# A change to a kernel

A Trainium2 kernel in raw Bass. Each change is traced through the code before it is run; then its result is given, and at the end why.

## The inputs

The reference program's inputs, by name, type and shape:

~~~text
L0_attn_a_x: float32 [8, 512, 128]
L0_attn_a_time_maa_x: float32 [128]
L0_attn_a_time_maa_w: float32 [128]
L0_attn_a_time_maa_k: float32 [128]
L0_attn_a_time_maa_v: float32 [128]
L0_attn_a_time_maa_r: float32 [128]
L0_attn_a_time_maa_g: float32 [128]
L0_attn_a_time_maa_w1: float32 [128, 160]
L0_attn_a_time_maa_w2: float32 [5, 32, 128]
L0_attn_a_time_decay: float32 [128]
L0_attn_a_time_decay_w1: float32 [128, 64]
L0_attn_a_time_decay_w2: float32 [64, 128]
L0_attn_a_time_faaaa: float32 [16, 8]
L0_attn_a_W_r: float32 [128, 128]
L0_attn_a_W_k: float32 [128, 128]
L0_attn_a_W_v: float32 [128, 128]
L0_attn_a_W_g: float32 [128, 128]
L0_attn_a_W_o: float32 [128, 128]
L0_attn_a_ln_gamma: float32 [128]
L0_attn_a_ln_beta: float32 [128]
L0_attn_b_Wq: float32 [128, 128]
L0_attn_b_Wk: float32 [128, 128]
L0_attn_b_Wv: float32 [128, 128]
L0_attn_b_Wo: float32 [128, 128]
L0_attn_b_Wqp: float32 [128, 128]
L0_attn_b_Wkp: float32 [128, 128]
L0_attn_b_lambda_raw: float32 [16]
L0_ffn_router_w: float32 [8, 128]
L0_ffn_w1: float32 [8, 256, 128]
L0_ffn_w2: float32 [8, 128, 256]
~~~

## The kernel

This version passes the check below. Parts that the changes do not touch are left out, as marked.

~~~python
from contextlib import ExitStack
import numpy as np
import concourse.bass as bass
from concourse import mybir
ALU = mybir.AluOpType
ACT = mybir.ActivationFunctionType
F32 = mybir.dt.float32
F32R = mybir.dt.float32r
BF16 = mybir.dt.bfloat16
AX_X = mybir.AxisListType.X
P = 128
NB = 8
T = 512
TC = T // P
NT = NB * TC
C = 128
H = 16
HD = C // H
NE = 8
# ... lines 20 to 23 left out
HC = 2
LN_EPS = 1e-5
GN_EPS = 1e-5 * 8 ** 2
LOWEST = -3e38
EXPERT_SHAPES = dict(router=[P, NE], w1=[P, NE * HC * P], w2=[P, NE * HC * C])
def constants():
    rows = np.arange(P)
# ... lines 31 to 44 left out
        "codes": np.tile(np.arange(NE, 0, -1, dtype=np.float32), (P, TC)),
# ... lines 46 to 53 left out
        row = 32 * n if n < 4 else 0
# ... lines 55 to 84 left out
    def wait(self, engine):
        engine.wait_ge(self.landed, self.full)
class Rows:
    def __init__(self, nc, ctx):
        def sb(name, shape):
            return ctx.enter_context(nc.sbuf_tensor(name, shape, F32))
        self.x, self.ident = sb("x_rows", [P, NT * C]), sb("identity", [P, P])
        self.minus_half, self.codes = sb("minus_half", [P, TC]), sb("expert_codes", [P, TC * NE])
# ... lines 93 to 97 left out
    x, ident, codes, sel = rows.x, rows.ident, rows.codes, aps["selections"]
    with nc.Block() as block:
        @block.sync
        def _(sp):
            sp.dma_start(x[:, 0:EARLY], aps["x"][:, 0:EARLY]).then_inc(rows.loaded, 16)
            sp.dma_start(ident[:], aps["ident"]).then_inc(rows.loaded, 16)
            mixing.load(sp, aps["rwkv_weights"], aps["columns"], sel[:, 0:64 + 3 * P], sel[:, 64 + 3 * P:64 + 7 * P])
            sp.dma_start(x[:, EARLY:], aps["x"][:, EARLY:]).then_inc(rows.rest_loaded, 16)
            sp.dma_start(codes[:], aps["codes"]).then_inc(rows.rest_loaded, 16)
            experts.load(sp, aps["router"], aps["w1"], aps["w2"])
            attention.load(sp, aps["attn_weights"], sel[:, 64 + 2 * P:64 + 3 * P], sel[:, 64 + 7 * P:64 + 8 * P],
                           aps["lambda_raw"])
        @block.vector
        def _(v):
            v.wait_ge(rows.loaded, 32)
            nc.vector.memset(rows.minus_half[:], -0.5).then_inc(rows.started, 1)
        @block.gpsimd
        def _(pool):
            pool.wait_ge(rows.started, 1)
# ... lines 117 to 119 left out
class Steps:
    def __init__(self, engine, order, call, each):
        self.engine, self.order, self.start, self.each, self.n = engine, order, call * each, each, 0
    def __call__(self, instruction):
        self.n += 1
        instruction.then_inc(self.order, 1)
        self.engine.wait_ge(self.order, self.start + self.n)
    def done(self):
        assert self.n == self.each
# ... lines 129 to 131 left out
        self.stats = sb("stats", [P, TC, 6])
        self.sums = sb("sums", [P, TC, 3])
        self.gap = sb("gap", [P, TC])
# ... lines 135 to 143 left out
        self.normed = sem("normed")
    def on_vector(self, v, b, wait_free=None):
        self.statistics(v, b)
        self.scale(v, b, wait_free)
    def statistics(self, v, b):
        nc, step = self.nc, Steps(v, self.order, b, 3)
        for t in range(TC):
            last = nc.vector.bn_stats(self.stats[:, t, :], self.x[:, bass.ds(b * T + t * P, P)])
        step(last)
        even, odd = self.stats[:, :, 0:3], self.stats[:, :, 3:6]
        nc.vector.tensor_tensor(self.sums[:], even, odd, ALU.add)
        step(nc.vector.tensor_tensor(self.gap[:], even[:, :, 1], odd[:, :, 1], ALU.subtract))
        nc.vector.tensor_scalar(self.mean[:], self.sums[:, :, 1], 0.5, None, ALU.mult)
        nc.vector.scalar_tensor_tensor(self.gap_square[:], self.gap[:], 0.25, self.gap[:], ALU.mult, ALU.mult)
        step(nc.vector.tensor_scalar(self.inner[:], self.sums[:, :, 2], 1.0 / C, LN_EPS, ALU.mult, ALU.add))
        nc.vector.tensor_tensor(self.var_eps[:], self.inner[:], self.gap_square[:],
                                ALU.add).then_inc(self.variance_ready, 1)
        step.done()
    def scale(self, v, b, wait_free=None):
        nc = self.nc
        v.wait_ge(self.rstd_ready, b + 1)
        if wait_free is not None:
            v.wait_ge(*wait_free)
        for t in range(TC):
            last = nc.vector.tensor_scalar(self.xn[:, t * P:(t + 1) * P], self.x[:, bass.ds(b * T + t * P, P)],
                                           self.mean[:, t:t + 1], self.rstd[:, t:t + 1], ALU.subtract, ALU.mult)
        last.then_inc(self.normed, 1)
    def on_pool(self, pool, b):
        pool.wait_ge(self.variance_ready, b + 1)
        self.nc.gpsimd.tensor_tensor(self.rstd[:], self.var_eps[:], self.minus_half[:, 0:TC],
                                     ALU.pow).then_inc(self.rstd_ready, 1)
def rwkv_phase(nc, x, ident, minus_half, rest_loaded, started, loads):
# ... lines 176 to 180 left out
    with ExitStack() as ctx:
        def sb(name, shape, dt=F32):
            return ctx.enter_context(nc.sbuf_tensor(f"rwkv_{name}", shape, dt))
        def ps(name, shape=(P, T), dt=F32):
            return ctx.enter_context(nc.psum_tensor(f"rwkv_{name}", list(shape), dt))
        def sem(name):
            return ctx.enter_context(nc.semaphore(f"rwkv_{name}"))
        W_LORA1, W_LORA2, W_DECAY1, W_DECAY2 = 0, 160, 800, 864
        W_K, W_VA, W_VB, W_R, W_G, W_O, W_ALL = 992, 1120, 1248, 1376, 1504, 1632, 1760
# ... lines 190 to 194 left out
        norm = Norm(nc, sb, sem, x, minus_half, started)
        xT = sb("xT", [P, T + 1])
# ... lines 197 to 211 left out
        gate = sb("gate", [P, 2, T])
# ... lines 213 to 223 left out
        ps_t, ps_v, ps_y, ps_s = ps("ps_t"), ps("ps_v"), ps("ps_y"), ps("ps_s")
# ... lines 225 to 250 left out
        added = sem("added")
        block = ctx.enter_context(nc.Block())
        @block.tensor
        def _(pe):
            mm = nc.tensor.matmul
            loads.wait(pe)
            pe.wait_ge(prepared, 1)
            def turn(b):
                pe.wait_ge(norm.normed, b + 1)
                for t in range(TC):
                    last = nc.tensor.transpose(ps_t[:, t * P:(t + 1) * P], norm.xn[:, t * P:(t + 1) * P], ident[:])
                last.then_inc(turned, 1)
# ... lines 263 to 278 left out
            def term(b, s, f, first):
# ... lines 280 to 283 left out
                rows = slice(0, 32) if f == 4 else slice(0, P)
# ... lines 285 to 356 left out
            def chunk(b, s, first=False, late=False, last=False):
                spread_v(b, s, 0, first)
                for n in range(J):
                    if not first and n < 2:
                        tail(b - 1, n)
                    if not last:
                        front(b + 1, 1 - s, n)
                    if not first and n == 0:
                        sum_k(b - 1, 1, False)
                    if not first and n >= 2:
                        tail(b - 1, n)
                    if n + 1 < J:
                        spread_v(b, s, n + 1, first)
                    if n == 5:
                        sum_k(b, 0, first)
                        sum_ruk(b, first)
# ... lines 373 to 385 left out
        def _(act):
            fn = nc.scalar.activation
            loads.wait(act)
            def wait(semaphore, value):
                act.wait_ge(semaphore, value)
# ... lines 391 to 434 left out
            def chunk(b, s, first=False, late=False, last=False):
                for n in range(J):
                    if not last:
                        front(b + 1, 1 - s, n)
                    if not first:
                        tail(b - 1, n)
# ... lines 441 to 452 left out
        def _(pool):
            tt = nc.gpsimd.tensor_tensor
            def front(b, s, slot, first=False):
                if 2 <= slot < 7:
                    f = slot - 2
                    pool.wait_ge(mixed_ready, b * 5 + f + 1)
                    if not (first and f < 2):
                        done = {0: -1, 1: 0, 2: 3, 3: 5, 4: 7}[f]
                        pool.wait_ge(prod_done, b * PROD + done)
                    tt(xf[:, (f + s) % 2, :], mixed[:, (f + s) % 2, :], xT[:, 1:T + 1], ALU.add).then_inc(xf_ready, 1)
            def weigh(b, s, n, first):
                pool.wait_ge(state_ready, b * J + n + 1)
                if not first:
                    pool.wait_ge(sum_done, b * 2 - 1 if n < 4 else b * 2)
                tt(rs[:, n, :], recept[:, s, :], state[:, n, 0:T], ALU.mult).then_inc(rs_ready, 1)
            def chunk(b, s, first=False, late=False, last=False):
                for n in range(J):
                    weigh(b, s, n, first)
                    if not last:
                        front(b + 1, 1 - s, n)
                    if n == 5 and not (late or last):
                        norm.on_pool(pool, b + 2)
# ... lines 475 to 486 left out
        def _(v):
            tt, ts, stt = nc.vector.tensor_tensor, nc.vector.tensor_scalar, nc.vector.scalar_tensor_tensor
# ... lines 489 to 517 left out
            def tail(b, s, slot):
# ... lines 519 to 535 left out
                if slot == 5:
                    v.wait_ge(s_done, b * 4 + 4)
                    v.wait_ge(y_order, o + 6)
                    rows = x[:, bass.ds(b * T, T)]
# ... lines 540 to 552 left out
            def chunk(b, s, first=False, late=False, last=False):
                for n in range(J):
                    advance(b, s, n, first)
                    if n == 1:
                        if not first:
                            v.wait_ge(s_done, b * 4 - 3)
                        stt(ruk[:], recept[:, s, :], col[:, U:U + 1], key[:, s, :], ALU.mult,
                            ALU.mult).then_inc(ruk_ready, 1)
                    scan(b, s, n, first)
                    if not first and n < 2:
                        tail(b - 1, 1 - s, n)
                    if not last:
                        front(b + 1, 1 - s, n)
                    if not first and n >= 2:
                        tail(b - 1, 1 - s, n)
                    if n == 4 and not (late or last):
                        norm.statistics(v, b + 2)
                    if n == 7 and not (late or last):
                        norm.scale(v, b + 2)
# ... lines 572 to 584 left out
def attention_phase(nc, x, ident, minus_half, started, loads):
# ... lines 586 to 590 left out
    WIDTH = [2 * P, 2 * P, 3 * P, 4 * P]
    GROUPS = ((0, 1), (2,), (3,))
    NG = len(GROUPS)
    PLACE = {0: (0, 4 * P), 1: (4 * P, 3 * P), 3: (7 * P, P), 2: (8 * P, 2 * P)}
# ... lines 595 to 600 left out
    ORDERS = {
# ... lines 602 to 612 left out
    def turn_of(kind, b, name):
        place = ORDERS[kind].index(name)
        if kind in ("start", "start1", "start2"):
# ... lines 616 to 618 left out
        if kind in ("mid", "late"):
# ... lines 620 to 622 left out
    with ExitStack() as ctx:
        def sb(name, shape, dt=F32):
            return ctx.enter_context(nc.sbuf_tensor(f"attn_{name}", shape, dt))
        def ps(name, shape, dt=F32):
            return ctx.enter_context(nc.psum_tensor(f"attn_{name}", list(shape), dt))
        def sem(name):
            return ctx.enter_context(nc.semaphore(f"attn_{name}"))
        scratch = [[nc.dram_tensor(f"attn_scratch{s}{side}", (6, HD, H, T), F32, kind="Internal").ap()
                    for side in range(2)] for s in range(2)]
        w, mean_head, mask_f32, col = loads.tiles
        W_Q, W_K, W_QP, W_KP, W_V, W_O = (n * P for n in range(6))
        mask = sb("mask", [P, P], BF16)
        ident_b = sb("ident_b", [P, P], BF16)
        norm = Norm(nc, sb, sem, x, minus_half, started)
        xT = sb("xT", [P, T])
        value = [sb(f"value{s}", [P, 3, T]) for s in range(2)]
# ... lines 639 to 650 left out
        ps_h = [ps(f"ps_h{s}", [P, 2 * T]) for s in range(2)]
# ... lines 652 to 677 left out
        block = ctx.enter_context(nc.Block())
# ... lines 679 to 691 left out
        def _(sp):
# ... lines 693 to 717 left out
        def _(pe):
            mm = nc.tensor.matmul
# ... lines 720 to 725 left out
            def front(kind, b, name):
# ... lines 727 to 739 left out
                else:
                    at = {"q": W_Q, "k": W_K, "qp": W_QP, "kp": W_KP}[name]
                    last = mm(ps_f[:], w[:, at:at + P], xT[:], start=True, stop=True)
                last.then_inc(f_done, 1)
            def scores_for_maximum(b, q, n, first):
# ... lines 745 to 749 left out
                for place, t in enumerate(GROUPS[n % NG]):
                    at, width = place * 2 * P, WIDTH[t]
# ... lines 752 to 764 left out
            def scores(b, q, p, piece, first):
# ... lines 766 to 775 left out
                if piece < 2:
                    h = 2 * p + piece
                    for j in (0, 1, 3):
                        at, width = PLACE[j]
                        last = tile(out[:, at:at + width], h, j)
                else:
                    for h in (2 * p, 2 * p + 1):
                        at = (h % 2) * 2 * P
                        last = tile(out[:, at:at + 2 * P], h, 2)
                last.then_inc(h_done, 1)
            def weigh_values(b, s, g, first, tiles):
# ... lines 787 to 790 left out
                for j in tiles:
                    at, width = PLACE[j]
# ... lines 793 to 858 left out
            def body(kind, b, s):
                for q in range(2):
                    for p in range(4):
                        for piece in range(3):
                            scores(b, q, p, piece, kind == "first" and q == 0)
                            if not (kind == "last" and q == 1):
                                at = 2 * (3 * p + piece)
# ... lines 866 to 888 left out
        def _(act):
            fn = nc.scalar.activation
# ... lines 891 to 962 left out
            def turned_copy(kind, b):
                act.wait_ge(f_done, turn_of(kind, b, "FT") + 1)
                fn(oT[:], ps_f[:], ACT.Copy).then_inc(f_free, 1)
# ... lines 966 to 1019 left out
        def _(pool):
            tt = nc.gpsimd.tensor_tensor
            def zero_above(b, g, q, p):
                wait_apart(pool, exp_done, (b * 2 + q) * PIECES + 3 * p + 3, pool_passed)
                for j in range(TC):
                    at = PLACE[j][0]
# ... lines 1026 to 1029 left out
            def squares(b):
                for s in range(2):
                    pool.wait_ge(dve_feature, b * NV + 5 + s)
                    tt(tmp[s][:], amp[s][:], amp[s][:], ALU.mult).then_inc(pool_feature, 1)
            def products(b):
                for s in range(2):
                    pool.wait_ge(act_feature, b * NA + 8 + 2 * s)
                    pool.wait_ge(dve_feature, b * NV + 7 + s)
                    for n in (1, 2):
                        tt(value[s][:, n, :], value[s][:, n, :], amp[s][:], ALU.mult).then_inc(pool_feature, 1)
            def lows(b):
                for s in range(2):
                    pool.wait_ge(dve_feature, b * NV + 9 + s)
                    tt(parts[s][:, 3:6, :], value[s][:], parts[s][:, 0:3, :].bitcast(F32), ALU.subtract).then_inc(pool_feature, 1)
# ... lines 1044 to 1074 left out
        def _(v):
            tt, ts, stt = nc.vector.tensor_tensor, nc.vector.tensor_scalar, nc.vector.scalar_tensor_tensor
            norm.on_vector(v, 0)
            loads.wait(v)
# ... lines 1079 to 1082 left out
            ts(col[:, 0:1], col[:, 1:2], LAMBDA_MAX, None, ALU.mult)
            nc.vector.tensor_copy(mask[:], mask_f32[:])
            nc.vector.tensor_copy(ident_b[:], ident[:]).then_inc(prepared, 1)
            v.wait_ge(prepared, 1)
            def front(kind, b, step, first=False):
                got = lambda other: turn_of(kind, b - 2, other) + 1
                if step == "norm":
                    norm.on_vector(v, b)
                if step == "size":
                    for s, name in enumerate(("q", "k")):
                        v.wait_ge(f_free, got(name))
                        stt(tmp[s][:], value[s][:, 0, :], -1.0, value[s][:, 0, :], ALU.mult, ALU.max).then_inc(dve_feature, 1)
                if step == "phase":
                    for s in range(2):
                        v.wait_ge(act_feature, b * NA + 3 + s)
                        stt(value[s][:, 1, :], value[s][:, 2, :], -1.0, value[s][:, 2, :], ALU.mult, ALU.max).then_inc(dve_feature, 1)
                if step == "softplus":
                    for s in range(2):
                        v.wait_ge(act_feature, b * NA + 5 + s)
                        stt(amp[s][:], value[s][:, 0, :], 0.0, tmp[s][:], ALU.max, ALU.add).then_inc(dve_feature, 1)
                if step == "amplitude":
                    for s in range(2):
                        v.wait_ge(act_feature, b * NA + 13 + s)
                        if s == 0:
                            stt(amp[s][:], amp[s][:], col[:, 0:1], tmp[s][:], ALU.mult, ALU.mult).then_inc(dve_feature, 1)
                        else:
                            tt(amp[s][:], amp[s][:], tmp[s][:], ALU.mult).then_inc(dve_feature, 1)
                if step == "high":
                    for s in range(2):
# ... lines 1112 to 1114 left out
                        nc.vector.tensor_copy(parts[s][:, 0:3, :], value[s][:]).then_inc(dve_feature, 1)
            def take_maxima(b, q, n):
                u, h = b * 2 + q, n // NG
                v.wait_ge(g_done, u * UH * NG + n + 1)
                for place, t in enumerate(GROUPS[n % NG]):
                    at = place * 2 * P
                    last = nc.vector.tensor_reduce(maxima[:, t, h:h + 1], ps_g[n % 2][:, at:at + (t + 1) * P], AX_X,
                                                   ALU.max)
                last.then_inc(g_free, 1)
            def low_maxima(name, u):
                half = int(name.endswith("b"))
                v.wait_ge(neg_max_high, u * 2 + half + 1)
                stt(neg_max[half][:, 1, :], ps_f[0:4, :], -1.0, neg_max[half][:, 0, :].bitcast(F32), ALU.mult,
                    ALU.subtract).then_inc(f_free, 1)
            def normalise(kind, b, name, g, count):
                v.wait_ge(f_done, turn_of(kind, b, name) + 1)
                rows = ps_f[:].rearrange("p (n c) -> p n c", c=32)
                nc.vector.reciprocal(inv[:], rows[:, :, HD]).then_inc(inv_ready, 1)
                v.wait_ge(inv_ready, count + 1)
                tt(o_norm[:, :, 4 * g * HD:4 * (g + 1) * HD].rearrange("p t (h d) -> p t h d", d=HD),
                   rows[:, :, 0:HD].rearrange("p (t h) d -> p t h d", t=TC),
                   inv[:].rearrange("p (t h) -> p t h", t=TC).unsqueeze(3).broadcast_to([P, TC, 4, HD]),
                   ALU.mult).then_inc(f_free, 1)
            def add_output(kind, b, of):
                v.wait_ge(f_done, turn_of(kind, b, "FW") + 1)
                rows = x[:, bass.ds(of * T, T)]
                tt(rows, rows, ps_f[:], ALU.add).then_inc(f_free, 1)
            def between(kind, b, here):
# ... lines 1143 to 1148 left out
                if here == (0, 1, 1) and not last:
                    front(kind, b + 1, "high")
                if here == (0, 1, 1) and not first:
                    normalise(kind, b, "E3", 3, b * 4 - 1)
                if here == (0, 1, 2) and ahead:
                    norm.statistics(v, b + 2)
# ... lines 1155 to 1158 left out
                if here == (0, 3, 0) and ahead:
                    norm.scale(v, b + 2)
# ... lines 1161 to 1170 left out
                if here == (1, 2, 1) and ahead:
                    front(kind, b + 2, "phase")
                if here == (1, 3, 0) and ahead:
                    front(kind, b + 2, "softplus")
                if here == (1, 3, 1):
                    normalise(kind, b, "E2", 2, b * 4 + 2)
            def body(kind, b):
                for q in range(2):
                    for p in range(4):
                        for piece in range(3):
                            if not (kind == "last" and q == 1):
                                at = 2 * (3 * p + piece)
                                for n in (at, at + 1):
                                    take_maxima(b + q, 1 - q, n)
                            between(kind, b, (q, p, piece))
            for step in ("size", "phase", "softplus", "amplitude", "high"):
                front("start", 0, step, first=True)
            for step in ("norm", "size", "phase", "softplus"):
                front("start1", 1, step)
            for n in range(UH * NG):
                take_maxima(0, 0, n)
                if n == 5 * NG - 1:
                    low_maxima("M0a", 0)
            body("first", 0)
            with v.Fori(0, NB - 3) as i:
                body("mid", i + 1)
            body("late", NB - 2)
            body("last", NB - 1)
            normalise("end", 0, "E3", 3, NB * 4 - 1)
# ... lines 1200 to 1205 stand in the diff
        def ps(name, shape=(P, 512), dt=F32):
# ... lines 1207 to 1404 stand in the diff
        rows = Rows(nc, ctx)
        with ExitStack() as until_experts:
            experts = Loaded(nc, until_experts, "experts_in", **EXPERT_SHAPES)
            with ExitStack() as until_mixing:
                mixing = Loaded(nc, until_mixing, "mixing_in", w=[P, 1760], columns=[P, 10], sums=[P, 64 + 3 * P],
                                spread=[P, 4 * P])
                load(nc, aps, rows, mixing, experts, attention)
                rwkv_phase(nc, rows.x, rows.ident, rows.minus_half, rows.rest_loaded, rows.started, mixing)
            moe_phase(nc, "moe0", rows, experts)
        attention_phase(nc, rows.x, rows.ident, rows.minus_half, rows.started, attention)
        experts = Loaded(nc, ctx, "experts_again", **EXPERT_SHAPES)
        moe_phase(nc, "moe1", rows, experts, (aps["router"], aps["w1"], aps["w2"]))
        stored = ctx.enter_context(nc.semaphore("stored"))
        with nc.Block() as block:
            @block.sync
            def _(sp):
                sp.dma_start(out, rows.x[:]).then_inc(stored, 16)
                sp.wait_ge(stored, 16)
def kernel(**inputs):
    import concourse.bacc as bacc
    from concourse.bass_utils import run_bass_kernel_spmd
    nc = bacc.Bacc("TRN2", target_bir_lowering=False, num_devices=1)
    arrays = layout(inputs)
    aps = {n: nc.dram_tensor(f"in_{n}", a.shape, F32, kind="ExternalInput").ap() for n, a in arrays.items()}
    out = nc.dram_tensor("out_rows", (P, NT * C), F32, kind="ExternalOutput").ap()
    program(nc, aps, out)
    got = run_bass_kernel_spmd(nc, [{f"in_{n}": a for n, a in arrays.items()}], core_ids=[0])
    rows = got.results[0]["out_rows"]
    return rows.reshape(P, NT, C).transpose(1, 0, 2).reshape(NB, T, C)
~~~

## The check

Each version is built for the chip and then run in the instruction-level simulator with its race detector on. The run must end, and the outputs must be finite and agree with the reference within bounds. A version can fail by a data race, a semaphore race, a deadlock, NaN or inf, wrong values, a read of memory that it has not written, or a refusal by the build. The simulator fills memory that was never written with NaN and refuses most reads of bytes that still belong to an earlier tile. The race detector takes semaphore waits and drains, with what follows from them, as order. Queue order serves between TensorE's matmuls and transposes, except in the row-tile case below; on another engine it does not order a compute instruction's write after an earlier compute instruction's read, whatever the distance. It also counts as data races, when nothing orders them, two engines on one PSUM bank and 32-partition quadrant, reads included; two matmuls from different row tiles of one tiling mode into one bank and quadrant; and two Pool instructions in which different Q7 cores both read or both write the same 16 partitions, the cores being counted from each operand's start partition. A wait on an engine's compute instruction covers its earlier compute instructions. Most reads of SBUF or PSUM bytes last written under another tensor's name are refused, padding included.

## Change 1, to the kernel above

~~~diff
--- before.py
+++ after.py
@@ -1200,6 +1200,27 @@
             add_output("end", 0, NB - 1)
 def moe_phase(nc, phase, rows, loads, sources=None):
     x, ident, minus_half, codes, started = rows.x, rows.ident, rows.minus_half, rows.codes, rows.started
+    HT = HC * T
+    GATE_STEPS = 15
+    WHEN = {
+        1: dict(stats=(0, 0), scale=(0, 0), turn=(0, 1), copies=(0, 1), route=(0, 2), gates=[(0, 2 + n) for n in range(5)],
+                fold=(0, 7)),
+        2: dict(stats=(0, 1), scale=(0, 2), turn=(0, 3), copies=(0, 4), route=(1, 0), gates=[(1, n) for n in range(5)],
+                fold=(1, 5)),
+        3: dict(stats=(1, 0), scale=(1, 1), turn=(1, 2), copies=(1, 3), route=(1, 6),
+                gates=[(1, 6), (1, 7), (2, 0), (2, 1), (2, 2)], fold=(2, 3)),
+    }
+    for later in range(4, NB):
+        c = later - 2
+        WHEN[later] = dict(stats=(c, 0), scale=(c, 1), turn=(c, 2), copies=(c, 3), route=(c, 4),
+                           gates=[(c, 5), (c, 6), (c, 7), (c + 1, 0), (c + 1, 1)], fold=(c + 1, 2))
+    OUT_SLOT, ADD_SLOT = 5, 6
+    def due(stage, b, e):
+        return [c for c in WHEN if WHEN[c][stage] == (b, e)]
+    def gates_due(b, e):
+        return [(c, n) for c in WHEN for n, place in enumerate(WHEN[c]["gates"]) if place == (b, e)]
+    def pool_halves(g):
+        return (g + 1) // 2
     with ExitStack() as ctx:
         def sb(name, shape, dt=F32):
             return ctx.enter_context(nc.sbuf_tensor(f"{phase}_{name}", shape, dt))
@@ -1207,198 +1228,340 @@
             return ctx.enter_context(nc.psum_tensor(f"{phase}_{name}", list(shape), dt))
         def sem(name):
             return ctx.enter_context(nc.semaphore(f"{phase}_{name}"))
+        scratch = [nc.dram_tensor(f"{phase}_gates{s}", (NE * TC, P), F32, kind="Internal").ap() for s in range(2)]
         router, w1_cols, w2_cols = loads.tiles
         w1_high = sb("w1_high", [P, NE * HC * P], F32R)
         w1_low = sb("w1_low", [P, NE * HC * P], F32R)
+        w2_high = sb("w2_high", [P, NE * HC * C], F32R)
+        w2_low = sb("w2_low", [P, NE * HC * C], F32R)
         norm = Norm(nc, sb, sem, x, minus_half, started)
-        xT = sb("xT", [P, 2, T])
-        x_high = sb("x_high", [P, 2, T], F32R)
-        x_low = sb("x_low", [P, 2, T], F32R)
+        xT = sb("xT", [P, T])
+        x_high = sb("x_high", [P, 3, T], F32R)
+        x_low = sb("x_low", [P, 3, T], F32R)
         logits = sb("logits", [P, TC, NE])
         code = sb("code", [P, TC, NE])
         first = sb("first", [P, TC, NE])
         second = sb("second", [P, TC, NE])
         rest = sb("rest", [P, TC, NE])
         top = sb("top", [P, 4, TC])
-        share = sb("share", [P, 4, TC])
-        gate = sb("gate", [P, 2, TC, NE])
-        hidden = sb("hidden", [P, 2, HC, T])
+        gap = sb("gap_of_two", [P, TC])
+        tanh_gap = sb("tanh_gap", [P, TC])
+        share = sb("share", [P, 2, TC])
+        gate = sb("gate", [P, NE, TC])
+        gate_rows = sb("gate_rows", [NE * TC, P])
+        gate_all = sb("gate_all", [P, 2, NE, T])
+        hidden = sb("hidden", [P, 2, HT])
+        hidden_high = sb("hidden_high", [P, 2, HT], F32R)
+        hidden_low = sb("hidden_low", [P, 2, HT], F32R)
+        gated = sb("gated", [P, 2, T])
+        total = sb("total", [P, 2, T])
         ps_t = ps("ps_t")
-        ps_logits = ps("ps_logits")
-        ps_h = [[ps(f"ps_h{s}{k}") for k in range(HC)] for s in range(2)]
+        ps_r = ps("ps_r")
+        ps_h = [ps(f"ps_h{s}", (P, HT)) for s in range(2)]
         ps_y = [ps(f"ps_y{s}") for s in range(2)]
-        weights_split = sem("weights_split")
-        weight_high = sem("weight_high")
+        w1_rounded, w1_split = sem("w1_rounded"), sem("w1_split")
+        w2_rounded, w2_split = sem("w2_rounded"), sem("w2_split")
+        transposed = sem("transposed")
+        x_high_ready, x_low_ready = sem("x_high_ready"), sem("x_low_ready")
+        logits_done = sem("logits_done")
         gate_order = sem("gate_order")
-        gate_ready = sem("gate_ready")
-        transposed = sem("transposed")
-        high_ready = sem("high_ready")
-        low_ready = sem("low_ready")
-        logits_done = sem("logits_done")
-        gap_ready = sem("gap_ready")
-        exp_ready = sem("exp_ready")
-        hidden_done = sem("hidden_done")
+        tanh_ready = sem("tanh_ready")
+        second_ready = sem("second_ready")
+        gate_turned = sem("gate_turned")
+        gate_rows_ready = sem("gate_rows_ready")
+        gate_kept = sem("gate_kept")
+        gate_landed = [sem(f"gate_landed{e}") for e in range(NE)]
+        up_done = sem("up_done")
+        high_done = sem("high_done")
         gelu_done = sem("gelu_done")
-        y_done = sem("y_done")
-        y_used = sem("y_used")
+        low_by_dve, low_by_pool = sem("low_by_dve"), sem("low_by_pool")
+        down_done = sem("down_done")
+        gated_ready = sem("gated_ready")
+        summed = sem("summed")
+        out_turned = sem("out_turned")
+        added = sem("added")
         block = ctx.enter_context(nc.Block())
         @block.sync
         def _(sp):
             if sources is not None:
                 loads.load(sp, *sources)
-        @block.gpsimd
-        def _(pool):
-            with pool.Fori(0, NB) as b:
-                norm.on_pool(pool, b)
+            for c in range(NB):
+                sp.wait_ge(gate_rows_ready, c + 1)
+                sp.dma_start(scratch[c % 2], gate_rows[:]).then_inc(gate_kept, 16)
+                sp.wait_ge(gate_kept, 16 * (c + 1))
+                if c >= 2:
+                    sp.wait_ge(gated_ready, NE * (c - 1))
+                for e in range(NE):
+                    row = scratch[c % 2][e * TC:(e + 1) * TC, :].rearrange("t p -> (t p)")
+                    sp.dma_start(gate_all[:, c % 2, e, :], row.partition_broadcast(P)).then_inc(gate_landed[e], 16)
         @block.tensor
         def _(pe):
-            loads.wait(pe)
-            def turn(b):
-                pe.wait_ge(norm.normed, b + 1)
+            mm = nc.tensor.matmul
+            def turn(c):
+                pe.wait_ge(norm.normed, c + 1)
+                if c >= 1:
+                    pe.wait_ge(x_low_ready, c)
+                if c >= 4:
+                    pe.wait_ge(added, c - 3)
                 for t in range(TC):
                     last = nc.tensor.transpose(ps_t[:, t * P:(t + 1) * P], norm.xn[:, t * P:(t + 1) * P], ident[:])
                 last.then_inc(transposed, 1)
-            def route(b, s):
-                pe.wait_ge(high_ready, b + 1)
+            def route(c):
+                pe.wait_ge(x_high_ready, c + 1)
+                if c >= 1:
+                    pe.wait_ge(gate_rows_ready, c)
                 for t in range(TC):
-                    last = nc.tensor.matmul(ps_logits[:, t * NE:(t + 1) * NE], xT[:, s, t * P:(t + 1) * P],
-                                            router[:], start=True, stop=True)
+                    last = mm(ps_r[:, t * NE:(t + 1) * NE], xT[:, t * P:(t + 1) * P], router[:], start=True, stop=True)
                 last.then_inc(logits_done, 1)
-            def up(b, s, e, wait_slot=True):
+            def fold(c):
+                pe.wait_ge(gate_order, (c + 1) * GATE_STEPS)
+                nc.tensor.transpose(ps_r[0:NE * TC, P:2 * P], gate[:].rearrange("p e t -> p (e t)"),
+                                    ident[:]).then_inc(gate_turned, 1)
+            def up(g):
+                c, e = g // NE, g % NE
                 if e == 0:
-                    pe.wait_ge(low_ready, b + 1)
+                    pe.wait_ge(x_low_ready, c + 1)
+                if g >= 2:
+                    pe.wait_ge(gelu_done, g - 1)
                 for k in range(HC):
-                    if wait_slot:
-                        pe.wait_ge(gelu_done, (b * NE + e - 2) * HC + k + 1)
                     cols = slice((e * HC + k) * P, (e * HC + k + 1) * P)
-                    out = ps_h[e % 2][k]
-                    nc.tensor.matmul(out[:], w1_high[:, cols], x_high[:, s, :], start=True, stop=False)
-                    nc.tensor.matmul(out[:], w1_high[:, cols], x_low[:, s, :], start=False, stop=False)
-                    nc.tensor.matmul(out[:], w1_low[:, cols], x_high[:, s, :], start=False,
-                                     stop=True).then_inc(hidden_done, 1)
-            def down(b, e, wait_slot=True):
-                pe.wait_ge(gelu_done, (b * NE + e + 1) * HC)
-                if wait_slot:
-                    pe.wait_ge(y_used, b * NE + e - 1)
+                    out = ps_h[g % 2][:, k * T:(k + 1) * T]
+                    mm(out, w1_high[:, cols], x_high[:, c % 3, :], start=True, stop=False)
+                    mm(out, w1_high[:, cols], x_low[:, c % 3, :], start=False, stop=False)
+                    last = mm(out, w1_low[:, cols], x_high[:, c % 3, :], start=False, stop=True)
+                last.then_inc(up_done, 1)
+            def down(g):
+                e, s = g % NE, g % 2
+                pe.wait_ge(high_done, g + 1)
+                if g >= 2:
+                    pe.wait_ge(gated_ready, g - 1)
+                for k in range(HC):
+                    cols = slice((e * HC + k) * C, (e * HC + k + 1) * C)
+                    high = hidden_high[:, s, k * T:(k + 1) * T]
+                    mm(ps_y[s][:], w2_high[:, cols], high, start=(k == 0), stop=False)
+                    mm(ps_y[s][:], w2_low[:, cols], high, start=False, stop=False)
+                pe.wait_ge(low_by_dve, g + 1)
+                if s == 1:
+                    pe.wait_ge(low_by_pool, pool_halves(g))
+                for k in range(HC):
+                    cols = slice((e * HC + k) * C, (e * HC + k + 1) * C)
+                    last = mm(ps_y[s][:], w2_high[:, cols], hidden_low[:, s, k * T:(k + 1) * T], start=False,
+                              stop=(k == HC - 1))
+                last.then_inc(down_done, 1)
+            def turn_out(b):
+                pe.wait_ge(summed, (b + 1) * (NE - 1))
+                pe.wait_ge(x_low_ready, min(b + 3, NB - 1) + 1)
+                if b >= 1:
+                    pe.wait_ge(added, b)
                 for t in range(TC):
-                    for k in range(HC):
-                        cols = slice((e * HC + k) * P, (e * HC + k + 1) * P)
-                        last = nc.tensor.matmul(ps_y[e % 2][:, t * P:(t + 1) * P], hidden[:, e % 2, k, t * P:(t + 1) * P],
-                                                w2_cols[:, cols], start=(k == 0), stop=(k == HC - 1))
-                last.then_inc(y_done, 1)
-            def chunk(b, s, first=False, last=False):
+                    last = nc.tensor.transpose(ps_t[:, t * P:(t + 1) * P], total[:, b % 2, t * P:(t + 1) * P], ident[:])
+                last.then_inc(out_turned, 1)
+            loads.wait(pe)
+            turn(0)
+            route(0)
+            pe.wait_ge(w1_split, 2)
+            up(0)
+            up(1)
+            fold(0)
+            pe.wait_ge(w2_split, 1)
+            for b in range(NB):
                 for e in range(NE):
-                    if e + 1 < NE:
-                        up(b, s, e + 1, wait_slot=not (first and e + 1 < 2))
-                    elif not last:
-                        up(b + 1, 1 - s, 0)
-                    down(b, e, wait_slot=not (first and e < 2))
-                    if e == 4 and not last:
-                        turn(b + 1)
-                    if e == 5 and not last:
-                        route(b + 1, 1 - s)
-            turn(0)
-            route(0, 0)
-            pe.wait_ge(weights_split, 1)
-            up(0, 0, 0, wait_slot=False)
-            chunk(0, 0, first=True)
-            with pe.Fori(0, NB // 2 - 1) as i:
-                chunk(i * 2 + 1, 1)
-                chunk(i * 2 + 2, 0)
-            chunk(NB - 1, 1, last=True)
+                    g = b * NE + e
+                    for c in due("turn", b, e):
+                        turn(c)
+                    for c in due("route", b, e):
+                        route(c)
+                    for c in due("fold", b, e):
+                        fold(c)
+                    if e == OUT_SLOT and b >= 1:
+                        turn_out(b - 1)
+                    if g + 2 < NB * NE:
+                        up(g + 2)
+                    down(g)
+            turn_out(NB - 1)
         @block.scalar
         def _(act):
-            def copies(b, s):
-                act.wait_ge(transposed, b + 1)
-                nc.scalar.copy(xT[:, s, :], ps_t[:])
-                nc.scalar.copy(x_high[:, s, :], ps_t[:]).then_inc(high_ready, 1)
-            def gap(b):
-                act.wait_ge(gap_ready, b + 1)
-                nc.scalar.activation(share[:, 0, :], share[:, 3, :], ACT.Exp).then_inc(exp_ready, 1)
-            def gelu(b, e, wait_slot=True):
-                for k in range(HC):
-                    if wait_slot and k == 0:
-                        act.wait_ge(y_done, b * NE + e - 1)
-                    act.wait_ge(hidden_done, (b * NE + e) * HC + k + 1)
-                    nc.scalar.activation(hidden[:, e % 2, k, :], ps_h[e % 2][k][:], ACT.Gelu).then_inc(gelu_done, 1)
-            def chunk(b, s, first=False, last=False):
+            fn = nc.scalar.activation
+            def copies(c):
+                act.wait_ge(transposed, c + 1)
+                if c >= 1:
+                    act.wait_ge(logits_done, c)
+                nc.scalar.copy(xT[:], ps_t[:])
+                if c >= 3:
+                    act.wait_ge(up_done, (c - 2) * NE)
+                nc.scalar.copy(x_high[:, c % 3, :], ps_t[:]).then_inc(x_high_ready, 1)
+            def halve_gap(c):
+                act.wait_ge(gate_order, c * GATE_STEPS + 9)
+                fn(tanh_gap[:], gap[:], ACT.Tanh, scale=0.5).then_inc(tanh_ready, 1)
+            def copy_gate(c):
+                act.wait_ge(gate_turned, c + 1)
+                if c >= 1:
+                    act.wait_ge(gate_kept, 16 * c)
+                nc.scalar.copy(gate_rows[:], ps_r[0:NE * TC, P:2 * P]).then_inc(gate_rows_ready, 1)
+            def gelu(g):
+                s = g % 2
+                act.wait_ge(up_done, g + 1)
+                if g >= 2:
+                    act.wait_ge(down_done, g - 1)
+                fn(hidden_high[:, s, :], ps_h[s][:], ACT.Gelu).then_inc(high_done, 1)
+                if g >= 2:
+                    act.wait_ge(low_by_dve, g - 1)
+                fn(hidden[:, s, :], ps_h[s][:], ACT.Gelu).then_inc(gelu_done, 1)
+            nc.scalar.preload_act_table_set("gelu_and_others")
+            loads.wait(act)
+            copies(0)
+            nc.scalar.copy(w1_high[:, 0:HT], w1_cols[:, 0:HT]).then_inc(w1_rounded, 1)
+            nc.scalar.copy(w1_high[:, HT:], w1_cols[:, HT:]).then_inc(w1_rounded, 1)
+            halve_gap(0)
+            nc.scalar.copy(w2_high[:], w2_cols[:]).then_inc(w2_rounded, 1)
+            copy_gate(0)
+            for b in range(NB):
                 for e in range(NE):
-                    gelu(b, e, wait_slot=not (first and e < 2))
-                    if e == 5 and not last:
-                        copies(b + 1, 1 - s)
-                    if e == 6 and not last:
-                        gap(b + 1)
-            loads.wait(act)
-            nc.scalar.copy(w1_high[:], w1_cols[:]).then_inc(weight_high, 1)
-            copies(0, 0)
-            gap(0)
-            chunk(0, 0, first=True)
-            with act.Fori(0, NB // 2 - 1) as i:
-                chunk(i * 2 + 1, 1)
-                chunk(i * 2 + 2, 0)
-            chunk(NB - 1, 1, last=True)
+                    gelu(b * NE + e)
+                    for c in due("copies", b, e):
+                        copies(c)
+                    for c, n in gates_due(b, e):
+                        if n == 3:
+                            halve_gap(c)
+                    for c in due("fold", b, e):
+                        copy_gate(c)
+        @block.gpsimd
+        def _(pool):
+            tt = nc.gpsimd.tensor_tensor
+            def low(g):
+                s = g % 2
+                pool.wait_ge(gelu_done, g + 1)
+                if g >= 2:
+                    pool.wait_ge(down_done, g - 1)
+                tt(hidden_low[:, s, T:HT], hidden[:, s, T:HT], hidden_high[:, s, T:HT].bitcast(F32),
+                   ALU.subtract).then_inc(low_by_pool, 1)
+            def accumulate(g):
+                b, e = g // NE, g % NE
+                if e == 0:
+                    return
+                pool.wait_ge(gated_ready, g + 1)
+                if e >= 2:
+                    pool.wait_ge(summed, b * (NE - 1) + e - 1)
+                tt(total[:, b % 2, :], total[:, b % 2, :], gated[:, g % 2, :], ALU.add).then_inc(summed, 1)
+            norm.on_pool(pool, 0)
+            pool.wait_ge(w2_rounded, 1)
+            tt(w2_low[:], w2_cols[:], w2_high[:].bitcast(F32), ALU.subtract).then_inc(w2_split, 1)
+            for b in range(NB):
+                for e in range(NE):
+                    g = b * NE + e
+                    for c in due("stats", b, e):
+                        norm.on_pool(pool, c)
+                    if g % 2 == 1:
+                        low(g)
+                    if g >= 1:
+                        accumulate(g - 1)
+            accumulate(NB * NE - 1)
         @block.vector
         def _(v):
-            def low(b, s):
-                v.wait_ge(high_ready, b + 1)
-                nc.vector.tensor_tensor(x_low[:, s, :], ps_t[:], x_high[:, s, :].bitcast(F32),
-                                        ALU.subtract).then_inc(low_ready, 1)
-            def gates(b, s):
-                step = Steps(v, gate_order, b, 16)
-                wide = lambda column: column.unsqueeze(2).broadcast_to([P, TC, NE])
-                tt, ts, tr = nc.vector.tensor_tensor, nc.vector.tensor_scalar, nc.vector.tensor_reduce
-                v.wait_ge(logits_done, b + 1)
-                step(nc.vector.tensor_copy(logits[:], ps_logits[:, 0:TC * NE]))
-                step(tr(top[:, 0, :], logits[:], AX_X, ALU.max))
-                for pick, value, at, left in ((first, 0, 1, logits), (second, 2, 3, rest)):
-                    step(tt(pick[:], left[:], wide(top[:, value, :]), ALU.is_equal))
-                    step(tt(code[:], pick[:], codes[:].rearrange("p (t e) -> p t e", t=TC), ALU.mult))
-                    step(tr(top[:, at, :], code[:], AX_X, ALU.max))
-                    step(tt(pick[:], code[:], wide(top[:, at, :]), ALU.is_equal))
-                    if pick is first:
-                        step(nc.vector.scalar_tensor_tensor(rest[:], first[:], LOWEST, logits[:], ALU.mult, ALU.add))
-                        step(tr(top[:, 2, :], rest[:], AX_X, ALU.max))
-                tt(share[:, 3, :], top[:, 2, :], top[:, 0, :], ALU.subtract).then_inc(gap_ready, 1)
-                v.wait_ge(exp_ready, b + 1)
-                step(ts(share[:, 1, :], share[:, 0, :], 1.0, None, ALU.add))
-                step(nc.vector.reciprocal(share[:, 1, :], share[:, 1, :]))
-                step(tt(share[:, 2, :], share[:, 0, :], share[:, 1, :], ALU.mult))
-                tt(first[:], first[:], wide(share[:, 1, :]), ALU.mult)
-                step(tt(second[:], second[:], wide(share[:, 2, :]), ALU.mult))
-                tt(gate[:, s], first[:], second[:], ALU.add).then_inc(gate_ready, 1)
-                step.done()
-                v.wait_ge(gate_ready, b + 1)
-            def add(b, s, e):
-                v.wait_ge(y_done, b * NE + e + 1)
-                if e:
-                    v.wait_ge(y_used, b * NE + e)
-                for t in range(TC):
-                    rows = x[:, bass.ds(b * T + t * P, P)]
-                    last = nc.vector.scalar_tensor_tensor(rows, ps_y[e % 2][:, t * P:(t + 1) * P],
-                                                          gate[:, s, t, e:e + 1], rows, ALU.mult, ALU.add)
-                last.then_inc(y_used, 1)
-            def chunk(b, s, last=False):
-                for e in range(NE):
-                    add(b, s, e)
-                    if not last:
-                        if e == 2:
-                            norm.on_vector(v, b + 1, (transposed, b + 1))
-                        if e == 4:
-                            low(b + 1, 1 - s)
-                        if e == 5:
-                            gates(b + 1, 1 - s)
+            tt, ts, tr = nc.vector.tensor_tensor, nc.vector.tensor_scalar, nc.vector.tensor_reduce
+            stt = nc.vector.scalar_tensor_tensor
+            wide = lambda column: column.unsqueeze(2).broadcast_to([P, TC, NE])
+            codes_by_tile = codes[:].rearrange("p (t e) -> p t e", t=TC)
+            def low_x(c):
+                v.wait_ge(x_high_ready, c + 1)
+                if c >= 3:
+                    v.wait_ge(up_done, (c - 2) * NE)
+                tt(x_low[:, c % 3, :], ps_t[:], x_high[:, c % 3, :].bitcast(F32), ALU.subtract).then_inc(x_low_ready, 1)
+            def scale(c):
+                norm.scale(v, c, (transposed, c) if c else None)
+            def gates(c, part):
+                at = c * GATE_STEPS
+                if part == 0:
+                    v.wait_ge(logits_done, c + 1)
+                    nc.vector.tensor_copy(logits[:], ps_r[:, 0:TC * NE]).then_inc(gate_order, 1)
+                    v.wait_ge(gate_order, at + 1)
+                    tr(top[:, 0, :], logits[:], AX_X, ALU.max).then_inc(gate_order, 1)
+                    v.wait_ge(gate_order, at + 2)
+                    tt(first[:], logits[:], wide(top[:, 0, :]), ALU.is_equal).then_inc(gate_order, 1)
+                if part == 1:
+                    v.wait_ge(gate_order, at + 3)
+                    tt(code[:], first[:], codes_by_tile, ALU.mult).then_inc(gate_order, 1)
+                    v.wait_ge(gate_order, at + 4)
+                    tr(top[:, 1, :], code[:], AX_X, ALU.max).then_inc(gate_order, 1)
+                    v.wait_ge(gate_order, at + 5)
+                    tt(first[:], code[:], wide(top[:, 1, :]), ALU.is_equal).then_inc(gate_order, 1)
+                if part == 2:
+                    v.wait_ge(gate_order, at + 6)
+                    stt(rest[:], first[:], LOWEST, logits[:], ALU.mult, ALU.add).then_inc(gate_order, 1)
+                    v.wait_ge(gate_order, at + 7)
+                    tr(top[:, 2, :], rest[:], AX_X, ALU.max).then_inc(gate_order, 1)
+                    v.wait_ge(gate_order, at + 8)
+                    tt(gap[:], top[:, 2, :], top[:, 0, :], ALU.subtract).then_inc(gate_order, 1)
+                    tt(second[:], rest[:], wide(top[:, 2, :]), ALU.is_equal).then_inc(gate_order, 1)
+                if part == 3:
+                    v.wait_ge(gate_order, at + 10)
+                    tt(code[:], second[:], codes_by_tile, ALU.mult).then_inc(gate_order, 1)
+                    v.wait_ge(gate_order, at + 11)
+                    tr(top[:, 3, :], code[:], AX_X, ALU.max).then_inc(gate_order, 1)
+                    v.wait_ge(tanh_ready, c + 1)
+                    ts(share[:, 0, :], tanh_gap[:], -0.5, 0.5, ALU.mult, ALU.add)
+                    ts(share[:, 1, :], tanh_gap[:], 0.5, 0.5, ALU.mult, ALU.add).then_inc(gate_order, 1)
+                if part == 4:
+                    v.wait_ge(gate_order, at + 13)
+                    if c >= 1:
+                        v.wait_ge(gate_turned, c)
+                    tt(second[:], code[:], wide(top[:, 3, :]), ALU.is_equal)
+                    tt(first[:], first[:], wide(share[:, 0, :]), ALU.mult).then_inc(gate_order, 1)
+                    v.wait_ge(gate_order, at + 14)
+                    tt(second[:], second[:], wide(share[:, 1, :]), ALU.mult).then_inc(second_ready, 1)
+                    v.wait_ge(second_ready, c + 1)
+                    tt(gate[:].rearrange("p e t -> p t e"), first[:], second[:], ALU.add).then_inc(gate_order, 1)
+            def low(g):
+                s, width = g % 2, HT if g % 2 == 0 else T
+                v.wait_ge(gelu_done, g + 1)
+                if g >= 2:
+                    v.wait_ge(down_done, g - 1)
+                tt(hidden_low[:, s, 0:width], hidden[:, s, 0:width], hidden_high[:, s, 0:width].bitcast(F32),
+                   ALU.subtract).then_inc(low_by_dve, 1)
+            def weigh(g):
+                b, e = g // NE, g % NE
+                v.wait_ge(gate_landed[e], 16 * (b + 1))
+                v.wait_ge(down_done, g + 1)
+                if e == 0:
+                    if b >= 2:
+                        v.wait_ge(out_turned, b - 1)
+                    out = total[:, b % 2, :]
+                else:
+                    done = b * (NE - 1) + e - 2
+                    if done >= 1:
+                        v.wait_ge(summed, done)
+                    out = gated[:, g % 2, :]
+                tt(out, ps_y[g % 2][:], gate_all[:, b % 2, e, :], ALU.mult).then_inc(gated_ready, 1)
+            def add(b):
+                v.wait_ge(out_turned, b + 1)
+                rows_of = x[:, b * T:(b + 1) * T]
+                tt(rows_of, rows_of, ps_t[:], ALU.add).then_inc(added, 1)
             norm.on_vector(v, 0)
             loads.wait(v)
-            v.wait_ge(weight_high, 1)
-            nc.vector.tensor_tensor(w1_low[:], w1_cols[:], w1_high[:].bitcast(F32),
-                                    ALU.subtract).then_inc(weights_split, 1)
-            low(0, 0)
-            gates(0, 0)
-            chunk(0, 0)
-            with v.Fori(0, NB // 2 - 1) as i:
-                chunk(i * 2 + 1, 1)
-                chunk(i * 2 + 2, 0)
-            chunk(NB - 1, 1, last=True)
+            low_x(0)
+            for n, cols in enumerate((slice(0, HT), slice(HT, NE * HC * P))):
+                v.wait_ge(w1_rounded, n + 1)
+                tt(w1_low[:, cols], w1_cols[:, cols], w1_high[:, cols].bitcast(F32), ALU.subtract).then_inc(w1_split, 1)
+            for part in range(5):
+                gates(0, part)
+            for b in range(NB):
+                for e in range(NE):
+                    g = b * NE + e
+                    low(g)
+                    if g >= 1:
+                        weigh(g - 1)
+                    for c in due("stats", b, e):
+                        norm.statistics(v, c)
+                    for c in due("scale", b, e):
+                        scale(c)
+                    for c in due("copies", b, e):
+                        low_x(c)
+                    for c, n in gates_due(b, e):
+                        gates(c, n)
+                    if e == ADD_SLOT and b >= 1:
+                        add(b - 1)
+            weigh(NB * NE - 1)
+            add(NB - 1)
 def program(nc, aps, out):
     with ExitStack() as ctx:
         attention = Loaded(nc, ctx, "attention_in", w=[P, 6 * P], mean_head=[P, P], mask=[P, P], columns=[P, 5])
~~~

### Trace

1. Hunks in order.
 - Before the pools: `HT`, `GATE_STEPS = 15`, the schedule `WHEN`, `due`, `gates_due`, `pool_halves`.
 - Buffers: DRAM `scratch[2]`; SBUF `w2_high/low`, three-slot `x_high/x_low`, `gate_rows`, `gate_all` (2 slots), `hidden*`, `gated`, `total`. PSUM: `ps_t`, `ps_r`, two-bank `ps_h` x2, `ps_y` x2.
 - Semaphores: a new set, with `gate_landed[e]` one per expert.
 - sync: stores gates, then broadcasts them. tensor, scalar, gpsimd, vector: rewritten, loops unrolled over 64 values of g.

2. Space. PSUM is 1+1+4+2 = 8 banks, exactly full. The largest SBUF items are `gate_all` 32 KiB, four weight splits 32 KiB, three hidden buffers 24 KiB and `x_high/x_low` 12 KiB; with x, experts and the rest the total is near 155 KiB, far from 208.

3. Gate count. Part 0 gives 3, part 1 gives 3 (6), part 2 gives 4 (10), part 3 gives 3 (13; the first share write has no increment), part 4 gives 2 (15). This equals `GATE_STEPS`. `halve_gap` waits `c * GATE_STEPS + 9`, which is the `gap` write. The softmax of two becomes 0.5 -/+ 0.5 tanh(gap/2) with gap = second - first, so the first share is right.

4. Layout. `gate` is [p, e, t]; the fold gives rows e*TC+t, so four rows flattened give token t*128+p, matching `hidden` columns. `w2` as stationary gives [C, T]; `turn_out` turns it back into rows. Values agree.

5. `ps_t`. turn(4) at (2,2) follows turn_out(0) at (1,5) and waits `added` 1; turn_out(0) follows turn(3) and waits `x_low_ready` 4; turn_out(4) at (5,5) follows turn(7) and waits 8. `x_low_ready` follows ScalarE's reads through `x_high_ready`. No bank overlap remains.

6. `ps_r`. route(c) waits `gate_rows_ready` c, after ScalarE's read of the previous fold; fold(c) waits all 15 steps, after VectorE's logits read. Closed. `gate` is rewritten only after `gate_turned` c.

7. `x_high[c % 3]`: copies(4) waits `up_done` 16, all of chunk 1. `xT` waits `logits_done`. `xn` waits `transposed` c. `mean` in statistics(c) follows scale(c-1) because the first Steps wait covers VectorE's earlier instructions. All hold.

8. `hidden_high[s]` in gelu(g) waits `down_done` g-1; down(g-2) itself waited for both `low_by_dve` and, for odd g, `low_by_pool`, so all readers are done. `ps_h` waits `gelu_done` g-1. `ps_y` waits `gated_ready` g-1. Closed.

9. `gated`: is `done = b * (NE - 1) + e - 2` too small at e = 1? For g = 9 it waits `summed` 6, but the earlier reader of slot 1 is accumulate(7), which makes `summed` 7. The same weigh(9) first waits `down_done` 10; down(9) waits `low_by_pool` 5, which is low(9), issued on Pool after accumulate(7). A wait on an engine's compute instruction covers its earlier compute instructions, so the order exists. For e = 2 the wait is 7, enough. `total` waits `out_turned` b-1 from b = 2.

10. Deadlock, first trips. ScalarE's copy_gate(0) needs fold(0), which follows up(0) and up(1); neither waits for a gelu. `w2_split` needs `w2_rounded`, issued before copy_gate(0). At (0,1) Pool's on_pool(2) needs statistics(2), which follows weigh(0) and hence down(0), not down(1). Middle: turn(4) at (2,2) needs scale at (2,1) and add(0) at (1,6). Last: turn_out(7) needs `summed` 56 and `added` 7, both produced without it. No cycle.

11. DRAM `scratch[c % 2]` is rewritten before the `gated_ready` wait. For c = 2, `gate_rows_ready` 3 rests on gates(2, 4) at (1,4), after weigh(11), which had waited for all chunk 0 landings. The order rests on those landings being what the waits name.

12. Is `gate_landed[e]` unambiguous? Chunk 0 and chunk 1 broadcasts both do `.then_inc(gate_landed[e], 16)`, and weigh(e) waits `16 * (b + 1)`, so 16 for chunk 0. For c = 1 there is no `gated_ready` wait, since `if c >= 2`. What precedes the c = 1 broadcasts is `gate_rows_ready` 2, from copy_gate(1) at (0,7), after fold(1), after gates(1, 4) on VectorE at (0,6). VectorE had then issued weigh(5), so experts 0 to 5 were seen landed. down(6), earlier on TensorE, needs only `gated_ready` 5; gelu(7) needs `down_done` 6. None reaches weigh(6) or weigh(7).

13. So chunk 0's DMA for expert 6 or 7 and chunk 1's can be outstanding together on one semaphore, while weigh(6) waits for 16. Does the queue separate them? The Trainium skill's DMA page says completion is not FIFO per issuing engine, and that two in-flight DMAs sharing a semaphore can satisfy an earlier wait with the later one's partial counts. The `gate_kept` 32 wait names another DMA on the same queue, which by that page says nothing of the earlier broadcast.

14. Later chunks are looser. For c = 2, `gated_ready` 8 covers chunk 0 only, and the fold at (1,5) follows weigh(11), leaving experts 4 to 7 of chunk 1. For c = 4, the fold at (3,2) follows weigh(24), leaving experts 1 to 7 of chunk 3. The pattern repeats in both phases.

15. Operands: Pool touches only SBUF; f32r tiles are written by rounding writers and, on VectorE and Pool, read through bitcast. `preload_act_table_set` appears nowhere else in the print; its acceptance is not shown.

16. Weighing. Data, banks, values and progress close. The one gap is step 13: the wait for 16 on `gate_landed[6]` can be met by increments of two DMAs. The forecast is a semaphore race, with the doubt that the detector may count one DMA queue as ordered.

Verdict before the run: it fails with a semaphore race (chance of passing: 42 in 100).

### Result

The version passed the check. It also gave the right result on a Trainium2 chip.

## Why change 1 passed

A near version failed with a data race:

~~~text
PsumBankConflict: PSUM bank conflict (core 0): DVE READ(moe0_ps_r) and the earlier PE WRITE(moe0_ps_r) both use PSUM bank 1, partitions 0-31, and nothing orders them: the earlier instruction is PE instruction #450 and engine DVE is only synchronized with PE instructions through #449.
Prior Instruction I-2480 :  PE Matmult wait:S[moe0_gate_rows_ready]>=1 out=[dt.float32@moe0_ps_r_set+128:[[512, 32], [1, 128]]] in=[dt.float32@identity_set:[[128, 128], [1, 128]], dt.float32@moe0_gate_set:[[32, 128], [1, 32]]] start_tensor_calc=True stop_tensor_calc=True is_transpose=True tile_size=(128, 32) tile_position=(0, 0)  update:S[moe0_gate_turned]++1
[cut]
~~~

From that version to this one:

~~~diff
--- before.py
+++ after.py
@@ -1206,11 +1206,13 @@
         1: dict(stats=(0, 0), scale=(0, 0), turn=(0, 1), copies=(0, 1), route=(0, 2), gates=[(0, 2 + n) for n in range(5)],
                 fold=(0, 7)),
-        2: dict(stats=(0, 1), scale=(0, 2), turn=(0, 3), copies=(0, 4), route=(0, 4),
-                gates=[(0, 7), (1, 0), (1, 1), (1, 2), (1, 3)], fold=(1, 4)),
+        2: dict(stats=(0, 1), scale=(0, 2), turn=(0, 3), copies=(0, 4), route=(1, 0), gates=[(1, n) for n in range(5)],
+                fold=(1, 5)),
+        3: dict(stats=(1, 0), scale=(1, 1), turn=(1, 2), copies=(1, 3), route=(1, 6),
+                gates=[(1, 6), (1, 7), (2, 0), (2, 1), (2, 2)], fold=(2, 3)),
     }
-    for later in range(3, NB):
+    for later in range(4, NB):
         c = later - 2
-        WHEN[later] = dict(stats=(c, 0), scale=(c, 1), turn=(c, 2), copies=(c, 3), route=(c, 3),
-                           gates=[(c, 4), (c, 5), (c, 6), (c, 7), (c + 1, 0)], fold=(c + 1, 1))
+        WHEN[later] = dict(stats=(c, 0), scale=(c, 1), turn=(c, 2), copies=(c, 3), route=(c, 4),
+                           gates=[(c, 5), (c, 6), (c, 7), (c + 1, 0), (c + 1, 1)], fold=(c + 1, 2))
     OUT_SLOT, ADD_SLOT = 5, 6
     def due(stage, b, e):
@@ -1308,5 +1310,5 @@
                 pe.wait_ge(x_high_ready, c + 1)
                 if c >= 1:
-                    pe.wait_ge(gate_order, (c - 1) * GATE_STEPS + 1)
+                    pe.wait_ge(gate_rows_ready, c)
                 for t in range(TC):
                     last = mm(ps_r[:, t * NE:(t + 1) * NE], xT[:, t * P:(t + 1) * P], router[:], start=True, stop=True)
@@ -1314,6 +1316,4 @@
             def fold(c):
                 pe.wait_ge(gate_order, (c + 1) * GATE_STEPS)
-                if c >= 1:
-                    pe.wait_ge(gate_rows_ready, c)
                 nc.tensor.transpose(ps_r[0:NE * TC, P:2 * P], gate[:].rearrange("p e t -> p (e t)"),
                                     ident[:]).then_inc(gate_turned, 1)
~~~

The place most likely to break is bank `ps_r`. It holds two things: logits in columns 0 to 31, written by `route` and read by VectorE, and the turned gates from column `P`, written by `fold` and read by ScalarE. Disjoint columns do not help: the check and the Trainium skill's PSUM page count bank and 32-partition quadrant.

In the near version `route(2)` sat at (0,4), before `fold(1)` at (0,7), and the logits read `gates(2, 0)` was also due at (0,7). Its `logits_done` wait names a matmul older than the fold. The message's prior instruction is a transpose waiting for `gate_rows_ready` 1, so `fold(1)`. The DVE read is likely `gates(2, 0)`, and #449 likely the end of `down(6)`, which `weigh(6)` had waited for.

Now `pe.wait_ge(gate_rows_ready, c)` stands in `route`. `route(2)` follows `fold(1)` and ScalarE's copy of it, so `logits_done` 3 covers that fold. `fold(2)` then waits `gate_order` 45, past the logits read. The bank has one user at a time.

The schedule had to move as well: with `route(2)` still at (0,4), that wait would need `fold(1)` later on the same queue, a deadlock (not run). The wait removed from `fold` is implied by `route(c)` before it.

The trace in hindsight. Step 13 went wrong: "by that page says nothing of the earlier broadcast". It took the page's non-FIFO warning without its condition, a later DMA on fewer engines than the earlier one. The page also says each engine's semaphore write lands only after every earlier write from that engine.

The store's slowest dim is 32 and the broadcast's 128, so by the page's rule both likely use 16 engines. Then `sp.wait_ge(gate_kept, 16 * (c + 1))`, printed before the broadcasts, makes every engine finish the previous chunk's broadcasts before new ones are issued. The two DMAs of step 13 are not in flight together. How the detector models this is not printed; it accepted it.

Step 12 omitted that wait from what precedes the broadcasts, and step 14 repeats the error. Step 11 should also rest the scratch reuse on `gate_kept`. Step 6 found the real protection in `ps_r`, though it did not say that `logits_done` covers the previous fold.

To carry over. When successive DMAs from one queue share a semaphore, check whether a full wait on an intervening DMA over the same engines already covers the earlier one. When two uses share a PSUM bank, check that each reader's wait names an instruction after the other use's last write.
